# Graph convolution: edge-weighted messages summed per node, gated residual node update

A Trainium2 kernel in raw Bass, and a series of changes to it. Each change is traced through the code, then its result is given.

A node phase normalises 3125 node rows, writes a product table to DRAM and prepares windows, raw rows and a cleared `agg`. The main block then walks 104 groups of four 128-edge tiles as 26 iterations of four slots: Pool gathers table rows into `gath`, PE runs the hidden, weight and scatter matmuls, ACT applies Silu and seeds the weight banks, and DVE forms the products and adds each window into `agg`. Three iterations behind, node tiles of 125 rows are turned into output by PE, ACT and DVE, and are stored by SP and ACT. In PSUM, banks 0 and 1 hold the hidden values, 2 to 5 the weights and 6 and 7 the scattered sums, and `o_ps[0]` sits in the upper columns of bank 7. Within the block, counting semaphores order the engines.

## The inputs

The reference program's inputs, by name, type and shape:

~~~text
x: float32 [3125, 160]
src: int32 [53125]
dst: int32 [53125]
edge_attr_4: float32 [53125, 4]
edge_attr_8: float32 [53125, 8]
L0_gnn_W1_s: float32 [64, 64]
L0_gnn_W1_v: float32 [32, 32]
L0_gnn_fc_w1: float32 [8, 64]
L0_gnn_fc_b1: float32 [64]
L0_gnn_fc_w2: float32 [64, 192]
L0_gnn_fc_b2: float32 [192]
L0_gnn_W2_s: float32 [96, 96]
L0_gnn_W2_v: float32 [96, 32]
L0_gnn_Wsc_s: float32 [64, 96]
L0_gnn_Wsc_v: float32 [32, 32]
~~~

## The kernel

This version passes the check below. Parts that the changes do not touch are left out, as marked.

~~~python
from contextlib import ExitStack
import concourse.bass as bass
from concourse import mybir
F32 = mybir.dt.float32
I32 = mybir.dt.int32
ALU = mybir.AluOpType
ACT = mybir.ActivationFunctionType
AX = mybir.AxisListType
N = 3125
E = 53125
D = 160
S0, V0, NC = 64, 32, 3
VD = V0 * NC
NB, HID, WN = 8, 64, 192
TE = 128
QT = 4
NQ = -(-E // (TE * QT))
NT = NQ * QT
EP = NT * TE
SLOTS = 4
NI = NQ // SLOTS
WIN = 12
AC = 4
NTN = 125
NN = N // NTN
WIDE = 112
G = 5
NG = NN // G
LEAD = 3
EPS = 1e-5
DVE_CLEAR = 5120
WARM_NODES = 17
PC = 320
RAW_FROM, RAW_TO = 1, NI - 1
NR = RAW_TO - RAW_FROM
RG = 6
HEAD_RAW = 3
assert NR % RG == 0
NS, ROWS = 6, 32
SLOW_FROM = NI - NS
NA, ACT_ROWS = 3, 18
ACT_FROM = NI - NA
LAST = E - (NT - 1) * TE
FETCHED = [((SLOW_FROM + m) * SLOTS + 1) * QT + QT - 1 for m in range(NS)] + [
    ((ACT_FROM + m) * SLOTS + 2) * QT + QT - 1 for m in range(NA)] + [NT - 1]
assert 0 < LAST <= ROWS and FETCHED[-1] == ((NI - 1) * SLOTS + SLOTS - 1) * QT + QT - 1
assert NI * SLOTS == NQ and NN * NTN == N and NG * G == NN and NI - LEAD == NN - 2
def build(nc, x, src_raw, src_t, src_q, dst_t, dst_q, sh_t, emb_t, w1s, w1v, fc1, fb1, fc2, fb2, w2s, w2v, wscs, wscv, out):
    ctx = ExitStack()
    with ctx:
        def sb(name, shape, dt=F32):
            return ctx.enter_context(nc.sbuf_tensor(name, shape, dt))
        def sem(name):
            return ctx.enter_context(nc.semaphore(name))
# ... lines 55 to 75 left out
        M = sb("M", [128, QT, WIN])
        S = sb("S", [128, 2, QT, WIN, 4])
# ... lines 78 to 81 left out
        ps = ctx.enter_context(nc.psum_tensor("ps", [128, 8, 512], F32))
# ... lines 83 to 94 left out
        table = nc.dram_tensor("table", [N, D], F32, kind="Internal").ap()
# ... lines 96 to 98 left out
        def vec(ap):
            return ap.rearrange("p (m c) -> p c m", c=NC)
        tmp = ctx.enter_context(ExitStack())
        def sbt(name, shape, dt=F32):
            return tmp.enter_context(nc.sbuf_tensor(name, shape, dt))
# ... lines 104 to 146 left out
        TABLE_IN = 32 * len(stores)
        def hT_ps(t):
            return ps[0:VD, t % 4, 0:2 * NTN].rearrange("p (a n) -> p a n", a=2)
        def prod_ps(t):
            return ps[0:NTN, 4 + (t // 2) % 3, 256 * (t % 2):256 * (t % 2) + S0 + 128]
        minb_ps, most_ps = ps[:, 7, 0:NT], ps[0:1, 3, 0:NQ]
        def pair_ps(k):
            return ps[0:NTN, 4 + k % 3, :].rearrange("p (t d) -> p t d", d=256)[:, :, 0:D]
        def node_sp(sp):
            sp.dma_start(raw_i[:, :], src_raw).then_inc(s_rawi, 16)
            for g in range(NG):
                for lo, hi in ((0, WIDE), (WIDE, NTN)):
                    sp.dma_start(x_sb[lo:hi, g * G:g * G + G, :], xv[lo:hi, g * G:g * G + G, :]).then_inc(s_x[g], 16)
            sp.dma_start(src_sb[:, :], src_t).then_inc(s_src, 16)
            sp.dma_start(dq[:, :, :], dst_q).then_inc(s_dq, 16)
            sp.dma_start(dst_sb[:, :], dst_t).then_inc(s_idx, 16)
            for m, t in enumerate(FETCHED):
                sp.dma_start(slow_i[:, m * TE:m * TE + TE], src_q[t:t + 1, :]).then_inc(s_slow, 16)
            sp.dma_start(sh_sb[:, :, :], sh_t).then_inc(s_idx, 16)
            sp.wait_ge(s_oz, 1)
            for dst, w in other_loads:
                sp.dma_start(dst, w).then_inc(s_wo, 16)
            for t0, t1, pairs in stores:
                sp.wait_ge(s_sb, pairs)
                for lo, hi in ((0, WIDE), (WIDE, NTN)):
                    sp.dma_start(tablev[lo:hi, t0:t1, :], prod[lo:hi, t0:t1, :]).then_inc(s_tabw, 16)
            sp.wait_ge(s_spread, 1)
# ... lines 174 to 194 left out
        def node_act(act):
# ... lines 196 to 210 left out
            def products(k):
                t1 = min(2 * k + 2, NN)
                act.wait_ge(s_prod, t1)
                nc.scalar.copy(prod[:, 2 * k:t1, :], pair_ps(k)[:, 0:t1 - 2 * k, :]).then_inc(s_sb, 1)
            def clear(lo, hi):
                nc.scalar.copy(agg[:, lo:hi], zero[:, 0:1].broadcast_to([128, hi - lo])).then_inc(s_cact, 1)
            def std(g):
                act.wait_ge(s_stat, g + 1)
                sl = slice(g * G, g * G + G)
                nc.scalar.activation(rstd[:, sl], meanvar[:, sl, 1], ACT.Sqrt, bias=eps[0:NTN, 0:1]).then_inc(s_std, 1)
            def raw_std(g):
                act.wait_ge(s_rmv, g + 1)
                sl = slice(g * RG, g * RG + RG)
                nc.scalar.activation(raw_rstd[:, sl], raw_mv[:, sl, 1], ACT.Sqrt, bias=eps[:, 0:1]).then_inc(s_rstd2, 1)
# ... lines 225 to 238 left out
        def node_dve(dve):
            chain = [0]
            def link(ins):
                chain[0] += 1
                ins.then_inc(s_dve, 1)
                dve.wait_ge(s_dve, chain[0])
# ... lines 245 to 253 left out
            def scale_and_bias(g):
                sl = slice(g * G, g * G + G)
                dve.wait_ge(s_std, g + 1)
                link(nc.vector.reciprocal(rstd[:, sl], rstd[:, sl]))
                nc.vector.scalar_tensor_tensor(nmr[:, sl], meanvar[:, sl, 0], -1.0, rstd[:, sl],
                                               ALU.mult, ALU.mult).then_inc(s_rstd, 1)
                dve.wait_ge(s_rstd, g + 1)
            def normalised(g):
                for t in range(g * G, g * G + G):
                    nc.vector.tensor_scalar(z_sb[:, t, :], x_sb[:, t, :], rstd[:, t:t + 1], nmr[:, t:t + 1],
                                            ALU.mult, ALU.add).then_inc(s_z, 1)
            def minima():
                dve.wait_ge(s_dq, 16)
                dve.wait_ge(s_iota, 1)
                nc.vector.tensor_reduce(dmax[:, :], dq[:, :, :], AX.X, ALU.max)
                link(nc.vector.tensor_reduce(dmin[:, :], dq[:, :, :], AX.X, ALU.min))
                link(nc.vector.scalar_tensor_tensor(early[:, :], dmin[:, :], -float(SLOTS),
                                                    qrow[:, :].broadcast_to([NQ, QT]), ALU.mult, ALU.add))
                nc.vector.tensor_tensor(spread[:, :], dmax[:, :], dmin[:, :], ALU.subtract)
                link(nc.vector.tensor_scalar(early[:, :], early[:, :], float(NTN * (SLOTS * (LEAD - 1) - 2)), float(WIN),
                                             ALU.is_gt, ALU.mult))
                link(nc.vector.tensor_tensor(spread[:, :], spread[:, :], early[:, :], ALU.add))
                nc.vector.tensor_tensor(diag[:, :, :], dmin[:, :].unsqueeze(1).broadcast_to([NQ, NQ, QT]),
                                        ident[0:NQ, 0:NQ].unsqueeze(2).broadcast_to([NQ, NQ, QT]), ALU.mult)
                nc.vector.tensor_reduce(most[:, :], spread[:, :], AX.X, ALU.max).then_inc(s_mm, 1)
            def output_weights():
                dve.wait_ge(s_wo, 16 * len(other_loads))
                dve.wait_ge(s_wn, 16 * len(node_loads))
                nc.vector.tensor_tensor(w_own[:, :, :], w_v_in[:, 1, :].unsqueeze(1).broadcast_to([VD, NC, V0]),
                                        own_c[:, :].unsqueeze(2).broadcast_to([VD, NC, V0]), ALU.mult)
                for ap, k in ((wo_v[:, :], c), (wo_s[0:96, :], c), (wo_s[96:128, :], c * 3.0 ** -0.5)):
                    nc.vector.tensor_scalar_mul(ap, ap, k)
            def raw_moments(g):
                dve.wait_ge(s_raw[g], 16 * RG)
                for r in range(g * RG, g * RG + RG):
                    nc.vector.bn_stats(raw_stats[:, r, :], raw[:, r, :]).then_inc(s_rstat, 1)
                dve.wait_ge(s_rstat, g * RG + RG)
                for r in range(g * RG, g * RG + RG):
                    ins = nc.vector.bn_aggr(raw_mv[:, r, :], raw_stats[:, r, :])
                ins.then_inc(s_rmv, 1)
            def raw_scale(g):
                sl = slice(g * RG, g * RG + RG)
                dve.wait_ge(s_rstd2, g + 1)
                nc.vector.reciprocal(raw_rstd[:, sl], raw_rstd[:, sl])
                nc.vector.tensor_copy(raw_mean[:, sl], raw_mv[:, sl, 0]).then_inc(s_rinv, 1)
            def windows():
                dve.wait_ge(s_idx, 32)
                dve.wait_ge(s_minb, 1)
                nc.vector.scalar_tensor_tensor(dstrel[:, 0:NT], dst_sb[:, :], float(WIN), minb_ps,
                                               ALU.add, ALU.subtract)
                nc.vector.tensor_scalar_add(base[:, :], minb_ps[0:1, :], -float(WIN)).then_inc(s_base, 1)
            def passes_needed():
                dve.wait_ge(s_row, 1)
                link(nc.vector.tensor_reduce(widest[:, :], most_ps, AX.X, ALU.max))
                nc.vector.tensor_scalar_add(widest_i[:, :], widest[:, :], 1.0).then_inc(s_spread, 1)
                dve.wait_ge(s_base, 1)
                dve.wait_ge(s_spread, 1)
            nc.vector.memset(zero[:, :], 0.0).then_inc(s_zero, 1)
            nc.vector.memset(eps[:, :], EPS).then_inc(s_zero, 1)
            nc.vector.memset(ps[64:96, 0:4, 0:2 * NTN], 0.0)
            nc.vector.memset(ps[64:96, 0, 2 * TE:3 * TE], 0.0).then_inc(s_pz, 1)
            nc.vector.memset(ones[:, :], 1.0).then_inc(s_ones, 1)
            nc.vector.memset(w_s[S0:VD, :], 0.0)
# ... lines 317 to 319 left out
            link(nc.vector.tensor_reduce(own_c[:, :], ident[0:VD, 0:VD].rearrange("p (m c) -> p c m", c=NC),
                                         AX.X, ALU.add))
            nc.vector.tensor_scalar_mul(own_c[:, :], own_c[:, :], b).then_inc(s_own, 1)
            tile_stats(0)
            mean_and_variance(0)
            for g in range(NG):
                if g + 1 < NG:
                    tile_stats(g + 1)
                    mean_and_variance(g + 1)
                scale_and_bias(g)
                normalised(g)
            minima()
            raw_moments(0)
            windows()
            passes_needed()
            output_weights()
            for g in range(1, HEAD_RAW):
                raw_moments(g)
            nc.vector.memset(agg[:, 0:DVE_CLEAR], 0.0).then_inc(s_clear, 1)
            for g in range(HEAD_RAW):
                raw_scale(g)
            dve.wait_ge(s_rinv, HEAD_RAW)
            dve.wait_ge(s_clear, 1)
            dve.wait_ge(s_iota, 2)
            dve.wait_ge(s_cact, 1)
        def node_pe(pe):
            pe.wait_ge(s_ident, 2)
            for _ in range(WARM_NODES):
                nc.tensor.matmul(ps[:, 7, 0:128], ident[:, :], ident[:, :], start=True, stop=True)
            pe.wait_ge(s_pz, 1)
            for t in range(NN + 2):
# ... lines 351 to 357 left out
                if t >= 2:
# ... lines 359 to 365 left out
                    nc.tensor.matmul(prod_ps(u)[:, S0:S0 + 128], hT[:, u, 1, :], w_tab[:, :],
                                     start=True, stop=True).then_inc(s_prod, 1)
            pe.wait_ge(s_ones, 1)
            pe.wait_ge(s_mm, 1)
            nc.tensor.matmul(minb_ps, ones[:, :], diag.rearrange("p q t -> p (q t)"),
                             start=True, stop=True).then_inc(s_minb, 1)
            nc.tensor.transpose(most_ps, most[:, :], ident[0:NQ, 0:NQ]).then_inc(s_row, 1)
            pe.wait_ge(s_hTsb, NN)
# ... lines 374 to 378 left out
        P = sb("P", [128, 2, QT, PC])
# ... lines 380 to 399 left out
        def hid_ps(u):
            return ps[:, u % 2, 0:2 * TE]
# ... lines 402 to 407 left out
            if u == 2 and isinstance(i, int) and i >= ACT_FROM:
                return whole - 16 * (i - ACT_FROM + 1)
            if u < SLOTS - 1 or isinstance(i, int) and i < RAW_FROM:
                return whole
            return i * (16 * QT - 16) + 16 * (QT + RAW_FROM - 1)
        def w_ps(u):
            return ps[:, 2 + 2 * (u % 2):4 + 2 * (u % 2), :].rearrange("p b (j w) -> p (b j) w", j=2)
        def out_ps(u):
            return ps[:, 6 + u % 2, 0:QT * WIN * AC].rearrange("p (j n c) -> p j n c", j=QT, c=AC)
        def last_ps(j):
            lo = WIN * AC * (j % 2) * (j < 2)
            return ps[:, (2, 2, 3, 7)[j], lo:lo + WIN * AC].rearrange("p (n c) -> p n c", c=AC)
        o_ps = [ps[0:NTN, 7, 2 * TE:2 * TE + WN], ps[0:NTN, 1, 0:WN], ps[0:NTN, 0, 0:WN]]
        def of(t):
            return 0 if not isinstance(t, int) or t < NN - 2 else t - (NN - 3)
        node_sp(nc.sync)
        node_pool(nc.gpsimd)
        node_act(nc.scalar)
        node_dve(nc.vector)
        node_pe(nc.tensor)
        end = nc.values_load(widest_i[0:1, 0:1], min_val=1, max_val=N + WIN,
                             skip_runtime_bounds_check_because="dst lies in [0, N)")
        def passes():
            with nc.Block() as block:
                @block.sync
                def _(sp):
                    def embeddings(i, u):
                        q = i * SLOTS + u
                        if i > 0:
                            sp.wait_ge(p_hidps, q - SLOTS + 2)
                        sp.dma_start(emb[0:2 * NB, u:u + 2, :], emb_t[:, q * 2 * TE:(q + 2) * 2 * TE].rearrange(
                            "p (u e) -> p u e", u=2)).then_inc(p_emb[u // 2], 16)
                    def store(t):
                        sp.wait_ge(n_res, t + 1)
                        sp.dma_start(out[bass.ds(t * NTN, NTN), :], res[of(t)][:, :]).then_inc(n_out, 16)
                    def fetch(m, p, r):
                        sp.dma_start(slow[p:p + 1, m, :], table[bass.ds(r, 1), :]).then_inc(p_slow[m], 16)
                    def indices(n0, n1):
                        return nc.values_load_multi_w_load_instructions(
                            slow_i[0:1, n0:n1], engines=[mybir.EngineType.SP], min_val=0, max_val=N - 1,
                            skip_runtime_bounds_check_because="src lies in [0, N)")[1]
                    for i in range(NI):
                        n0 = ROWS * (i - 1)
                        n1 = min(n0 + ROWS, NS * TE)
                        for u in range(SLOTS):
                            if u % 2 == 0:
                                embeddings(i, u)
                            if i == 1 and u == 0:
                                sp.wait_ge(s_slow, 16 * len(FETCHED))
                                sp.wait_ge(s_tabw, TABLE_IN)
                            if 0 <= n0 < n1:
                                if u == 0:
# ... lines 460 to 466 left out
                            if i > LEAD and u == SLOTS - 1:
                                store(i - LEAD - 1)
                    store(NN - 3)
                    store(NN - 2)
                    sp.wait_ge(n_res, NN)
                    sp.dma_start(out[N - NTN:N - NTN + WIDE, :], res[2][0:WIDE, :]).then_inc(n_out, 16)
                    sp.wait_ge(n_out, 16 * NN + 16)
                @block.gpsimd
                def _(pool):
                    pool.wait_ge(s_tabw, TABLE_IN)
                    for q in range(NQ):
                        u = q % SLOTS
                        if q >= SLOTS:
                            pool.wait_ge(p_prod, q - SLOTS + 1)
                            pool.wait_ge(p_w, q - 1)
                        raw_tile = u == SLOTS - 1 and q // SLOTS >= RAW_FROM
                        slow_tile = u == 1 and q // SLOTS >= SLOW_FROM or u == 2 and q // SLOTS >= ACT_FROM
                        for j in range(QT - raw_tile - slow_tile):
                            t = q * QT + j
                            arrived = p_gath[u] if q < NQ - 1 else p_last[j]
                            nc.gpsimd.indirect_dma_start(
                                gath[:, u, j, :], None, table,
                                bass.IndirectOffsetOnAxis(ap=src_sb[:, t:t + 1], axis=0)).then_inc(arrived, 16)
                    for u in range(SLOTS):
                        pool.wait_ge(p_gath[u], landed(NI - 1 - u // (SLOTS - 1), u))
                    for j in range(QT - 1):
                        pool.wait_ge(p_last[j], 16)
                @block.scalar
                def _(act):
                    def node_columns(t, added):
# ... lines 497 to 501 left out
                        nc.scalar.copy(hTt.rearrange("p a n -> p (a n)"),
                                       hT_flat[:, bass.ds(t * (2 * NTN), 2 * NTN)]).then_inc(n_cols, 1)
                    def node_tile(t):
                        k = of(t)
                        act.wait_ge(n_ps, t + 1)
                        if not (isinstance(t, int) and (t == 0 or k)):
                            act.wait_ge(n_out, t * 16)
                        nc.scalar.activation(gates[k][:, :], o_ps[k][:, S0:96], ACT.Silu)
                        nc.scalar.activation(res[k][:, 0:S0], o_ps[k][:, 0:S0], ACT.Silu).then_inc(n_act, 1)
                    def step(i, u, tile=None):
                        q = i * SLOTS + u
                        act.wait_ge(p_hidps, q + 1)
                        if not (isinstance(i, int) and q < 2):
                            act.wait_ge(p_w, q - 1)
                        ins = nc.scalar.activation(hid[:, u % 2, :, :].rearrange("p g e -> p (g e)"), hid_ps(u), ACT.Silu,
                                                   bias=fb1_sb[:, 0:1])
                        if i >= SLOW_FROM and u == 0:
                            act.wait_ge(p_slow[i - SLOW_FROM], 16 * TE)
                            act.wait_ge(p_prod, q - 2)
                            ins = nc.scalar.copy(gath[:, 1, QT - 1, :], slow[:, i - SLOW_FROM, :])
                        if i >= ACT_FROM and u == 1:
                            act.wait_ge(p_slow[NS + i - ACT_FROM], 16 * TE)
                            act.wait_ge(p_prod, q - 2)
                            ins = nc.scalar.copy(gath[:, 2, QT - 1, :], slow[:, NS + i - ACT_FROM, :])
                        if i >= RAW_TO and u == 2:
                            act.wait_ge(p_slow[NS + NA], 16 * LAST)
                            act.wait_ge(p_prod, q - 2)
                            ins = nc.scalar.copy(gath[:, SLOTS - 1, QT - 1, :], slow[:, NS + NA, :])
                        with_raw = RAW_FROM <= i < RAW_TO
                        if with_raw and u == 0:
                            ins = nc.scalar.copy(hrT[:, :, :], rawT_ps)
                        if with_raw and u == 2:
                            act.wait_ge(p_prod, q - 2)
                            ins = nc.scalar.copy(gath[:, SLOTS - 1, QT - 1, :], raw_ps)
                        ins.then_inc(p_hid, 1)
                        if isinstance(i, int) and i == 0 and u < 2:
                            act.wait_ge(p_prime, 2 * u + 2)
                        else:
                            act.wait_ge(p_prod, q - 1)
                        nc.scalar.copy(w_ps(u)[:, :, 0:WN],
                                       fb2_sb[:, :].unsqueeze(1).broadcast_to([128, QT, WN])).then_inc(p_seed, 1)
                        if tile is not None and u == 0:
                            node_columns(tile, q * QT - 2 * QT)
                        if tile is not None and u == 1:
                            node_tile(tile)
                        if 1 <= i:
                            fetch_rows(i, u)
                    rows = []
                    def fetch_rows(i, u):
# ... lines 551 to 560 left out
                                max_val=N - 1, skip_runtime_bounds_check_because="src lies in [0, N)")[1]
                        for n in range(n0 + ACT_ROWS * u // SLOTS, min(n0 + ACT_ROWS * (u + 1) // SLOTS, n1)):
                            m, p = NS + n // TE, n % TE
                            act.dma_start(slow[p:p + 1, m, :], table[bass.ds(rows[n - n0], 1), :]).then_inc(p_slow[m], 16)
                    def raw_std(g):
                        act.wait_ge(p_rmv, g - HEAD_RAW + 1)
                        sl = slice(g * RG, g * RG + RG)
                        nc.scalar.activation(raw_rstd[:, sl], raw_mv[:, sl, 1], ACT.Sqrt,
                                             bias=eps[:, 0:1]).then_inc(p_rstd, 1)
                    for i in range(LEAD + 1):
                        for u in range(SLOTS):
                            step(i, u, i - LEAD if i >= LEAD else None)
                        if i == 1:
                            for g in range(HEAD_RAW, NR // RG):
                                raw_std(g)
                    for i in range(LEAD + 1, NI):
                        for u in range(SLOTS):
                            step(i, u, i - LEAD)
                    node_columns(NN - 2, (NQ - 2) * QT)
                    node_tile(NN - 2)
                    node_tile(NN - 1)
                    act.wait_ge(n_res, NN)
                    act.dma_start(out[N - NTN + WIDE:N, :], res[2][WIDE:NTN, :]).then_inc(n_out, 16)
                @block.vector
                def _(dve):
# ... lines 586 to 588 left out
                    dve.wait_ge(p_win, 1)
                    nc.vector.tensor_scalar_mul(base_i[:, :], base[:, :], float(AC)).then_inc(p_win, 1)
                    dve.wait_ge(p_win, 2)
                    def matches(q):
                        t = q * QT
                        if not (isinstance(q, int) and q == 0):
                            dve.wait_ge(p_S, q)
                        nc.vector.tensor_tensor(M[:, :, :], iota[:, :].unsqueeze(1).broadcast_to([128, QT, WIN]),
                                                dstrel[:, bass.ds(t, QT)].unsqueeze(2).broadcast_to([128, QT, WIN]),
                                                ALU.is_equal).then_inc(p_M, 1)
                    def selectors(q, u):
                        dve.wait_ge(p_M, q + 1)
                        nc.vector.tensor_tensor(
                            S[:, u % 2, :, :, :], M[:, :, :].unsqueeze(3).broadcast_to([128, QT, WIN, 4]),
                            sh_sb[:, bass.ds(q * QT, QT), :].unsqueeze(2).broadcast_to([128, QT, WIN, 4]),
                            ALU.mult).then_inc(p_S, 1)
                    def products(i, q, u):
                        dve.wait_ge(p_gath[u], landed(i, u))
                        dve.wait_ge(p_w, q + 1)
                        w, g, pu = w_ps(u), gath[:, u, :, :], P[:, u % 2, :, :]
                        nc.vector.tensor_tensor(pu[:, :, 0:128].rearrange("p j (a m) -> p j a m", a=2),
                                                w[:, :, 0:128].rearrange("p j (a m) -> p j a m", a=2),
                                                g[:, :, 0:S0].unsqueeze(2).broadcast_to([128, QT, 2, S0]), ALU.mult)
                        for a in range(2):
                            lo = 128 + V0 * a
                            ins = nc.vector.tensor_tensor(
                                pu[:, :, 128:PC].rearrange("p j (c a m) -> p j c a m", c=NC, a=2)[:, :, :, a, :],
                                w[:, :, lo:lo + V0].unsqueeze(2).broadcast_to([128, QT, NC, V0]),
                                g[:, :, S0:D].rearrange("p j (c m) -> p j c m", c=NC), ALU.mult)
                        ins.then_inc(p_prod, 1)
                    def last_products(j):
                        u = SLOTS - 1
                        if j < QT - 1:
                            dve.wait_ge(p_last[j], 16)
                        dve.wait_ge(p_w, NQ)
                        w, g, pj = w_ps(u)[:, j, :], gath[:, u, j, :], P[:, u % 2, j, :]
                        nc.vector.tensor_tensor(
                            pj[:, 0:128].rearrange("p (a m) -> p a m", a=2),
                            w[:, 0:128].rearrange("p (a m) -> p a m", a=2),
                            g[:, 0:S0].unsqueeze(1).broadcast_to([128, 2, S0]), ALU.mult)
                        nc.vector.tensor_tensor(
                            pj[:, 128:PC].rearrange("p (c a m) -> p c a m", c=NC, a=2),
                            w[:, 128:WN].rearrange("p (a m) -> p a m", a=2).unsqueeze(1).broadcast_to([128, NC, 2, V0]),
                            g[:, S0:D].rearrange("p (c m) -> p c m", c=NC).unsqueeze(2).broadcast_to([128, NC, 2, V0]),
                            ALU.mult).then_inc(p_prod, 1)
                    def columns(q):
                        return nc.values_load_multi_w_load_instructions(
                            base_i[0:1, bass.ds(q * QT, QT)], engines=[mybir.EngineType.DVE], min_val=0,
                            max_val=(N - 1) * AC, skip_runtime_bounds_check_because="base is clamped to [0, N)")[1]
                    def add_windows(q, u, cols, more=True, tile=None):
                        dve.wait_ge(p_out, q + 1)
                        for j in range(QT):
                            if more and j == 0:
                                matches(q + 2)
                            if more and j == 1:
                                selectors(q + 2, u)
                            if tile is not None and j == 0:
                                dve.wait_ge(n_act, tile + 1)
                            if not (isinstance(q, int) and q == 0 and j == 0):
                                dve.wait_ge(p_agg, q * QT + j)
                            a = agg[:, bass.ds(cols[j], WIN * AC)]
                            nc.vector.tensor_tensor(a, out_ps(u)[:, j, :, :].rearrange("p n c -> p (n c)"), a,
                                                    ALU.add).then_inc(p_agg, 1)
                    def last_add(j, col):
                        dve.wait_ge(p_out, NQ + max(j, 1))
                        dve.wait_ge(p_agg, NT - QT + j)
                        a = agg[:, bass.ds(col, WIN * AC)]
                        nc.vector.tensor_tensor(a, last_ps(j).rearrange("p n c -> p (n c)"), a, ALU.add).then_inc(p_agg, 1)
                    def with_input(t):
                        if not (isinstance(t, int) and (t == 0 or of(t))):
                            dve.wait_ge(n_res, t)
                        nc.vector.scalar_tensor_tensor(xh[of(t)][:, :], z_flat[:, bass.ds(t * D, D)], 0.0,
                                                       x_flat[:, bass.ds(t * D, D)], ALU.max, ALU.add).then_inc(
                                                           n_xlast if of(t) else n_xh, 1)
                    def gated(t):
                        dve.wait_ge(n_act, t + 1)
                        g = gates[of(t)][:, :].unsqueeze(1).broadcast_to([NTN, NC, V0])
                        v = o_ps[of(t)][:, 96:192].rearrange("p (c m) -> p c m", c=NC)
                        nc.vector.tensor_tensor(vec(res[of(t)][:, S0:D]), v, g, ALU.mult).then_inc(n_gate, 1)
                    def residual(t):
                        if of(t):
                            dve.wait_ge(n_xlast, of(t))
                        else:
                            dve.wait_ge(n_xh, t + 1)
                        dve.wait_ge(n_gate, t + 1)
                        r = res[of(t)][:, :]
                        nc.vector.tensor_tensor(r, r, xh[of(t)][:, :], ALU.add).then_inc(n_res, 1)
                    def raw_moments(g):
                        dve.wait_ge(s_raw[g], 16 * RG)
                        for r in range(g * RG, g * RG + RG):
                            nc.vector.bn_stats(raw_stats[:, r, :], raw[:, r, :]).then_inc(p_rstat, 1)
                        dve.wait_ge(p_rstat, (g - HEAD_RAW + 1) * RG)
                        for r in range(g * RG, g * RG + RG):
                            ins = nc.vector.bn_aggr(raw_mv[:, r, :], raw_stats[:, r, :])
                        ins.then_inc(p_rmv, 1)
                    def raw_scale(g):
                        sl = slice(g * RG, g * RG + RG)
                        dve.wait_ge(p_rstd, g - HEAD_RAW + 1)
                        nc.vector.reciprocal(raw_rstd[:, sl], raw_rstd[:, sl])
                        nc.vector.tensor_copy(raw_mean[:, sl], raw_mv[:, sl, 0]).then_inc(p_rinv, 1)
                        dve.wait_ge(p_rinv, g - HEAD_RAW + 1)
                    def raw_rows(i):
                        r = i - RAW_FROM
# ... lines 692 to 697 left out
                                                       ALU.max, ALU.mult).then_inc(p_rh, 1)
                    def step(i, u, tile=None):
                        q = i * SLOTS + u
                        if isinstance(i, int) and q < 2:
                            matches(q)
                            selectors(q, u)
                        else:
                            cols = columns(q - 2)
                            if tile is not None and u == 0:
                                dve.wait_ge(n_cols, tile + 1)
                            if isinstance(i, int) and q == NQ - 1:
                                return last(tile, u, cols)
                            add_windows(q - 2, u, cols, tile=tile if u == 1 else None)
                        products(i, q, u)
                        if tile is not None:
                            if u == 1:
                                gated(tile)
                                with_input(tile)
                        if u == 0 and not (isinstance(i, int) and (i < RAW_FROM - 1 or i + 1 >= RAW_TO)):
                            if not (isinstance(i, int) and i < RAW_FROM):
                                dve.wait_ge(p_hidps, q + 1)
                            raw_rows(i + 1)
                        if tile is not None:
                            if u == 3:
                                residual(tile)
                            if u == 3 and isinstance(i, int) and i == NI - 2:
                                with_input(NN - 2)
                                with_input(NN - 1)
                    def last(tile, u, third):
                        cols, rest = columns(NQ - 2), columns(NQ - 1)
                        add_windows(NQ - 3, u, third)
                        last_products(0)
                        residual(tile)
                        last_products(1)
                        dve.wait_ge(n_cols, NN - 1)
                        add_windows(NQ - 2, SLOTS - 2, cols, more=False)
                        last_products(2)
                        last_products(3)
                        for j in range(QT):
                            last_add(j, rest[j])
                        gated(NN - 2)
                        residual(NN - 2)
                        gated(NN - 1)
                        residual(NN - 1)
                    for i in range(LEAD + 1):
                        for u in range(SLOTS):
                            step(i, u, i - LEAD if i >= LEAD else None)
                            if i == 1 and u < NR // RG - HEAD_RAW:
                                raw_moments(HEAD_RAW + u)
                            if i == 2 and u < NR // RG - HEAD_RAW:
                                raw_scale(HEAD_RAW + u)
                    with dve.Fori(LEAD + 1, SLOW_FROM) as i:
                        for u in range(SLOTS):
                            step(i, u, i - LEAD)
                    for i in range(SLOW_FROM, NI):
                        for u in range(SLOTS):
                            step(i, u, i - LEAD)
                    dve.wait_ge(p_agg, NT)
                @block.tensor
                def _(pe):
                    def prime(bank):
                        nc.tensor.matmul(ps[:, bank, 0:256 + WN], x_flat[:, 0:128], x_flat[:, 0:256 + WN],
                                         start=True, stop=True).then_inc(p_prime, 1)
                    def hidden(i, q, u):
                        with_raw = not (isinstance(i, int) and (i < RAW_FROM or i >= RAW_TO))
                        if with_raw and u == 0:
                            pe.wait_ge(p_rh, i - RAW_FROM + 1)
                        pe.wait_ge(p_emb[u // 2], (i + 1) * 16)
                        if not (isinstance(q, int) and q < 2):
                            pe.wait_ge(p_hid, q - 1)
                        ins = nc.tensor.matmul(hid_ps(u), fc1_sb[:, :], emb[:, u, :], start=True, stop=True)
                        if with_raw and u == 0:
                            nc.tensor.transpose(rawT_ps[0:S0, 0, :], hr[:, 0:S0], ident[:, :])
                            ins = nc.tensor.transpose(rawT_ps[:, 1, :], hr[:, S0:D], ident[:, :])
                        if with_raw and u == 2:
                            nc.tensor.matmul(raw_ps[:, 0:S0], hrT[0:S0, 0, :], w_s[0:S0, 0:S0], start=True, stop=True)
                            ins = nc.tensor.matmul(raw_ps[:, S0:D], hrT[:, 1, :], w_tab[:, 0:VD], start=True, stop=True)
                        ins.then_inc(p_hidps, 1)
                    def weights(q, u):
                        pe.wait_ge(p_hid, q + 1)
                        pe.wait_ge(p_seed, q + 1)
                        for g in range(2):
                            ins = nc.tensor.matmul(w_ps(u)[:, 2 * g:2 * g + 2, 0:WN], hid[:, u % 2, g, :], fc2_sb[:, :, :],
                                                   start=False, stop=True, skip_group_check=True)
                        ins.then_inc(p_w, 1)
                    def scatter_tile(pj, sj, oj):
                        nc.tensor.matmul(oj[0:64, :, 0:3], pj[:, 64:128], sj[:, :, 1:4], start=True, stop=True)
# ... lines 785 to 790 left out
                    def scatter(q, u):
                        pe.wait_ge(p_prod, q + 1)
                        pe.wait_ge(p_S, q + 1)
                        if not (isinstance(q, int) and q < 2):
                            pe.wait_ge(p_agg, (q - 1) * QT)
                        for j in range(QT):
                            ins = scatter_tile(P[:, u % 2, j, :], S[:, u % 2, j, :, :], out_ps(u)[:, j, :, :])
                        ins.then_inc(p_out, 1)
                    def last_scatter(j):
                        u = SLOTS - 1
                        pe.wait_ge(p_prod, NQ + j)
                        if j == 0:
                            pe.wait_ge(p_S, NQ)
                        if j == 3:
                            pe.wait_ge(p_agg, NT - 2 * QT)
                        scatter_tile(P[:, u % 2, j, :], S[:, u % 2, j, :, :], last_ps(j)).then_inc(p_out, 1)
                    def own_part(o, h0, h1):
                        nc.tensor.matmul(o[:, 0:96], h0, w_s[:, S0:], start=True, stop=False, skip_group_check=True)
                        nc.tensor.matmul(o[:, 96:192], h1, w_own.rearrange("p c k -> p (c k)"),
                                         start=False, stop=False, skip_group_check=True)
                    def sums_part(o, sums):
                        nc.tensor.matmul(o[:, 0:96], sums[3], wo_s[:, :], start=False, stop=False, skip_group_check=True)
                        for k in range(NC):
                            ins = nc.tensor.matmul(o[:, 96 + V0 * k:96 + V0 * (k + 1)], sums[k][0:VD, :], wo_v[:, :],
                                                   start=False, stop=(k == NC - 1), skip_group_check=True)
                        ins.then_inc(n_ps, 1)
                    def node_tile(t):
                        pe.wait_ge(n_cols, t + 1)
                        if not (isinstance(t, int) and t == 0):
                            pe.wait_ge(n_gate, t)
                        own_part(o_ps[of(t)], hTt[:, 0, :], hTt[:, 1, :])
                        sums_part(o_ps[of(t)], [aggT[:, k, :] for k in range(AC)])
                    def step(i, u, tile=None):
                        q = i * SLOTS + u
                        first = isinstance(i, int) and i == 0
                        if u < SLOTS - 1:
                            hidden(i, q + 1, u + 1)
                        elif not (isinstance(i, int) and i == NI - 1):
                            hidden(i + 1, q + 1, 0)
                        if not (first and u < 1):
                            weights(q - 1, u - 1)
                        if not (first and u < 2):
                            if tile is not None and u == 3:
                                pe.wait_ge(n_gate, tile + 1)
                            scatter(q - 2, u)
                        if tile is not None and u == 1:
                            node_tile(tile)
                    hidden(0, 0, 0)
                    for i in range(LEAD + 1):
                        for u in range(SLOTS):
                            if i == 0 and u < 2:
                                prime(2 + 2 * u)
                                prime(3 + 2 * u)
                            step(i, u, i - LEAD if i >= LEAD else None)
                    with pe.Fori(LEAD + 1, RAW_TO - 1) as i:
                        for u in range(SLOTS):
                            step(i, u, i - LEAD)
                    for i in range(RAW_TO - 1, NI):
                        for u in range(SLOTS):
                            step(i, u, i - LEAD)
                    weights(NQ - 1, SLOTS - 1)
                    scatter(NQ - 2, 0)
                    own_part(o_ps[2], hT[:, NN - 1, 0, :], hT[:, NN - 1, 1, :])
                    last_scatter(0)
                    last_scatter(1)
                    node_tile(NN - 2)
                    last_scatter(2)
                    last_scatter(3)
                    pe.wait_ge(p_agg, NT)
                    sums_part(o_ps[2], [agg_v[:, N - NTN:N, k] for k in range(AC)])
            nums = [s.num for s in pass_sems]
            assert max(nums) - min(nums) + 1 == len(nums)
# ... lines 863 to 867 left out
def kernel(**inputs):
# ... lines 869 to 896 left out
    aps = [nc.dram_tensor(k, v.shape, mybir.dt.from_np(v.dtype), kind="ExternalInput").ap() for k, v in arrays.items()]
    o = nc.dram_tensor("out", (N, D), F32, kind="ExternalOutput").ap()
# ... lines 899 to 902 left out
~~~

## The check

Each version is built for the chip and then run in the instruction-level simulator with its race detector on. The run must end, and the outputs must be finite and agree with the reference within bounds. A version can fail by a data race (a PSUM bank conflict among them), a semaphore race, a deadlock, NaN or inf, wrong values, a read of memory that it has not written, or a refusal by the build. The simulator fills memory that was never written with NaN and refuses most reads of bytes that still belong to an earlier tile.

## Change 1, to the kernel above

~~~diff
--- before.py
+++ after.py
@@ -28,13 +28,13 @@
 NG = NN // G
 LEAD = 3
 EPS = 1e-5
-DVE_CLEAR = 5120
+DVE_CLEAR = 8192
 WARM_NODES = 17
 PC = 320
 RAW_FROM, RAW_TO = 1, NI - 1
 NR = RAW_TO - RAW_FROM
 RG = 6
-HEAD_RAW = 3
+HEAD_RAW = 2
 assert NR % RG == 0
 NS, ROWS = 6, 32
 SLOW_FROM = NI - NS
@@ -329,13 +329,12 @@
                 scale_and_bias(g)
                 normalised(g)
             minima()
-            raw_moments(0)
             windows()
             passes_needed()
             output_weights()
-            for g in range(1, HEAD_RAW):
+            nc.vector.memset(agg[:, 0:DVE_CLEAR], 0.0).then_inc(s_clear, 1)
+            for g in range(HEAD_RAW):
                 raw_moments(g)
-            nc.vector.memset(agg[:, 0:DVE_CLEAR], 0.0).then_inc(s_clear, 1)
             for g in range(HEAD_RAW):
                 raw_scale(g)
             dve.wait_ge(s_rinv, HEAD_RAW)
@@ -417,7 +416,7 @@
         def last_ps(j):
             lo = WIN * AC * (j % 2) * (j < 2)
             return ps[:, (2, 2, 3, 7)[j], lo:lo + WIN * AC].rearrange("p (n c) -> p n c", c=AC)
-        o_ps = [ps[0:NTN, 7, 2 * TE:2 * TE + WN], ps[0:NTN, 1, 0:WN], ps[0:NTN, 0, 0:WN]]
+        o_ps = [ps[0:NTN, 1, 2 * TE:2 * TE + WN], ps[0:NTN, 1, 2 * TE:2 * TE + WN], ps[0:NTN, 0, 0:WN]]
         def of(t):
             return 0 if not isinstance(t, int) or t < NN - 2 else t - (NN - 3)
         node_sp(nc.sync)
@@ -476,9 +475,9 @@
                     pool.wait_ge(s_tabw, TABLE_IN)
                     for q in range(NQ):
                         u = q % SLOTS
-                        if q >= SLOTS:
-                            pool.wait_ge(p_prod, q - SLOTS + 1)
-                            pool.wait_ge(p_w, q - 1)
+                        if q >= SLOTS and q % 2 == 0:
+                            pool.wait_ge(p_prod, q - SLOTS + 2)
+                            pool.wait_ge(p_w, q)
                         raw_tile = u == SLOTS - 1 and q // SLOTS >= RAW_FROM
                         slow_tile = u == 1 and q // SLOTS >= SLOW_FROM or u == 2 and q // SLOTS >= ACT_FROM
                         for j in range(QT - raw_tile - slow_tile):
@@ -570,7 +569,7 @@
                     for i in range(LEAD + 1):
                         for u in range(SLOTS):
                             step(i, u, i - LEAD if i >= LEAD else None)
-                        if i == 1:
+                        if i == 0:
                             for g in range(HEAD_RAW, NR // RG):
                                 raw_std(g)
                     for i in range(LEAD + 1, NI):
@@ -635,15 +634,13 @@
                         return nc.values_load_multi_w_load_instructions(
                             base_i[0:1, bass.ds(q * QT, QT)], engines=[mybir.EngineType.DVE], min_val=0,
                             max_val=(N - 1) * AC, skip_runtime_bounds_check_because="base is clamped to [0, N)")[1]
-                    def add_windows(q, u, cols, more=True, tile=None):
+                    def add_windows(q, u, cols, more=True):
                         dve.wait_ge(p_out, q + 1)
                         for j in range(QT):
                             if more and j == 0:
                                 matches(q + 2)
                             if more and j == 1:
                                 selectors(q + 2, u)
-                            if tile is not None and j == 0:
-                                dve.wait_ge(n_act, tile + 1)
                             if not (isinstance(q, int) and q == 0 and j == 0):
                                 dve.wait_ge(p_agg, q * QT + j)
                             a = agg[:, bass.ds(cols[j], WIN * AC)]
@@ -707,12 +704,13 @@
                                 dve.wait_ge(n_cols, tile + 1)
                             if isinstance(i, int) and q == NQ - 1:
                                 return last(tile, u, cols)
-                            add_windows(q - 2, u, cols, tile=tile if u == 1 else None)
+                            add_windows(q - 2, u, cols)
                         products(i, q, u)
                         if tile is not None:
                             if u == 1:
+                                with_input(tile)
+                            if u == 2:
                                 gated(tile)
-                                with_input(tile)
                         if u == 0 and not (isinstance(i, int) and (i < RAW_FROM - 1 or i + 1 >= RAW_TO)):
                             if not (isinstance(i, int) and i < RAW_FROM):
                                 dve.wait_ge(p_hidps, q + 1)
@@ -742,9 +740,9 @@
                     for i in range(LEAD + 1):
                         for u in range(SLOTS):
                             step(i, u, i - LEAD if i >= LEAD else None)
+                            if i == 0 and u < NR // RG - HEAD_RAW:
+                                raw_moments(HEAD_RAW + u)
                             if i == 1 and u < NR // RG - HEAD_RAW:
-                                raw_moments(HEAD_RAW + u)
-                            if i == 2 and u < NR // RG - HEAD_RAW:
                                 raw_scale(HEAD_RAW + u)
                     with dve.Fori(LEAD + 1, SLOW_FROM) as i:
                         for u in range(SLOTS):
@@ -818,8 +816,8 @@
                         pe.wait_ge(n_cols, t + 1)
                         if not (isinstance(t, int) and t == 0):
                             pe.wait_ge(n_gate, t)
-                        own_part(o_ps[of(t)], hTt[:, 0, :], hTt[:, 1, :])
-                        sums_part(o_ps[of(t)], [aggT[:, k, :] for k in range(AC)])
+                        own_part(o_ps[0], hTt[:, 0, :], hTt[:, 1, :])
+                        sums_part(o_ps[0], [aggT[:, k, :] for k in range(AC)])
                     def step(i, u, tile=None):
                         q = i * SLOTS + u
                         first = isinstance(i, int) and i == 0
@@ -830,8 +828,6 @@
                         if not (first and u < 1):
                             weights(q - 1, u - 1)
                         if not (first and u < 2):
-                            if tile is not None and u == 3:
-                                pe.wait_ge(n_gate, tile + 1)
                             scatter(q - 2, u)
                         if tile is not None and u == 1:
                             node_tile(tile)
~~~

The change moves o_ps[0] and o_ps[1] to the upper columns of PSUM bank 1, drops the related n_act and n_gate waits, delays gated to u == 2, pairs the Pool waits and shifts the raw moment groups. Two things are to be checked: whether hid_ps matmuls in bank 1 stay clear of unread o_ps values, and whether the paired p_prod and p_w waits protect each gath slot and can be met.

`hid_ps(u)` is bank `u % 2`, columns 0 to 255, and `o_ps[0]` is now bank 1, columns 256 to 447, so no bytes overlap. At i = 3, PE's u = 0 step issues the hidden matmul of q = 13 into bank 1, and ACT's `Silu` of q = 13 reads it. PE's u = 1 step waits for `p_hid` and `p_seed` at 13, then in `node_tile(0)` for `n_cols` at 1, raised in ACT's step for q = 12. The scatter waits concern q = 11 and earlier. All can be met before that `Silu` has read, so `own_part` may write bank 1 during the read.

The Trainium skill, "PSUM — Partial Sum Buffer", counts this as a collision even at disjoint columns. The hidden matmul of q = 15 has the same fault against ACT's `o_ps[0]` reads, but stands behind `node_tile` on PE.

For Pool, `p_prod` at q - 2 covers the readers q - 4 and q - 3, and `p_w` at q needs only gathers already issued. The fault is in bank 1.

Verdict: it fails with a data race.

Result: the version failed with a data race.

~~~text
PsumBankConflict: PSUM bank conflict (core 0): PE WRITE(ps) and the earlier Activation READ(ps) both use PSUM bank 1, partitions 0-31, and nothing orders them: the earlier instruction is Activation instruction #132 and engine PE is only synchronized with Activation instructions through #127. Two engines may not access one 2048-byte PSUM bank within the same 32-partition quadrant at the same time, reads included and whether or not their bytes overlap (here partitions 0-127 on Activation and 0-124 on PE): the bank is one single-ported RAM per partition and the hardware does not arbitrate. On trn2 the NEFF runs to completion and NRT reports TRAINIUM_NC_ERROR_TYPE_PSUM_COLLISION (NRT_EXEC_COMPLETED_WITH_ERR, code 1004), a colliding read can return corrupted data and a colliding Activation or DVE write is mostly dropped; measured for every pairing of a PE write, an Activation read or write and a DVE read or write in one block, clean across quadrants and across banks. Order the two with a semaphore wait, or put them on different banks. (neuron-cc's scheduler fences such pairs, in a pass concourse does not run; Tile serializes the accesses to each PSUM bank.)
[cut]
~~~

## Change 2, to the kernel above

~~~diff
--- before.py
+++ after.py
@@ -28,13 +28,13 @@
 NG = NN // G
 LEAD = 3
 EPS = 1e-5
-DVE_CLEAR = 5120
+DVE_CLEAR = 8192
 WARM_NODES = 17
 PC = 320
 RAW_FROM, RAW_TO = 1, NI - 1
 NR = RAW_TO - RAW_FROM
 RG = 6
-HEAD_RAW = 3
+HEAD_RAW = 2
 assert NR % RG == 0
 NS, ROWS = 6, 32
 SLOW_FROM = NI - NS
@@ -329,13 +329,12 @@
                 scale_and_bias(g)
                 normalised(g)
             minima()
-            raw_moments(0)
             windows()
             passes_needed()
             output_weights()
-            for g in range(1, HEAD_RAW):
+            nc.vector.memset(agg[:, 0:DVE_CLEAR], 0.0).then_inc(s_clear, 1)
+            for g in range(HEAD_RAW):
                 raw_moments(g)
-            nc.vector.memset(agg[:, 0:DVE_CLEAR], 0.0).then_inc(s_clear, 1)
             for g in range(HEAD_RAW):
                 raw_scale(g)
             dve.wait_ge(s_rinv, HEAD_RAW)
@@ -476,9 +475,9 @@
                     pool.wait_ge(s_tabw, TABLE_IN)
                     for q in range(NQ):
                         u = q % SLOTS
-                        if q >= SLOTS:
-                            pool.wait_ge(p_prod, q - SLOTS + 1)
-                            pool.wait_ge(p_w, q - 1)
+                        if q >= SLOTS and q % 2 == 0:
+                            pool.wait_ge(p_prod, q - SLOTS + 2)
+                            pool.wait_ge(p_w, q)
                         raw_tile = u == SLOTS - 1 and q // SLOTS >= RAW_FROM
                         slow_tile = u == 1 and q // SLOTS >= SLOW_FROM or u == 2 and q // SLOTS >= ACT_FROM
                         for j in range(QT - raw_tile - slow_tile):
@@ -570,7 +569,7 @@
                     for i in range(LEAD + 1):
                         for u in range(SLOTS):
                             step(i, u, i - LEAD if i >= LEAD else None)
-                        if i == 1:
+                        if i == 0:
                             for g in range(HEAD_RAW, NR // RG):
                                 raw_std(g)
                     for i in range(LEAD + 1, NI):
@@ -707,7 +706,7 @@
                                 dve.wait_ge(n_cols, tile + 1)
                             if isinstance(i, int) and q == NQ - 1:
                                 return last(tile, u, cols)
-                            add_windows(q - 2, u, cols, tile=tile if u == 1 else None)
+                            add_windows(q - 2, u, cols)
                         products(i, q, u)
                         if tile is not None:
                             if u == 1:
@@ -742,9 +741,9 @@
                     for i in range(LEAD + 1):
                         for u in range(SLOTS):
                             step(i, u, i - LEAD if i >= LEAD else None)
+                            if i == 0 and u < NR // RG - HEAD_RAW:
+                                raw_moments(HEAD_RAW + u)
                             if i == 1 and u < NR // RG - HEAD_RAW:
-                                raw_moments(HEAD_RAW + u)
-                            if i == 2 and u < NR // RG - HEAD_RAW:
                                 raw_scale(HEAD_RAW + u)
                     with dve.Fori(LEAD + 1, SLOW_FROM) as i:
                         for u in range(SLOTS):
~~~

The change clears more of agg on DVE, moves the raw moment groups, pairs the Pool waits and no longer passes tile to add_windows. Two things are to be checked: whether DVE's reads of out_ps(1) in bank 7 stay ordered against the PE writes and ACT reads of o_ps[0] there, and whether raw_moments, raw_std and raw_scale meet in one order on both engines.

`out_ps(u)` is bank `6 + u % 2`, columns 0 to 191, so `out_ps(1)` shares bank 7 with `o_ps[0]` at columns 256 to 447. In PE's u = 1 step, `scatter(q - 2, u)` raises `p_out` to q - 1 and `node_tile(tile)` follows, writing `o_ps[0]`. ACT then waits for `n_ps`, reads bank 7 and raises `n_act`.

On DVE, `add_windows(q - 2, u, cols)` leaves `tile` at None, so `dve.wait_ge(n_act, tile + 1)` is never issued there. At i = 3, q = 13, it waits for `p_out` at 12 and for its own `p_S`, `p_M` and `p_agg`, and reads `out_ps(1)`. `gated` waits for `n_act` only after `products`. The reads can therefore run beside the matmuls of `node_tile(0)`, which the Trainium skill, "PSUM — Partial Sum Buffer", names a collision whatever the columns.

The raw groups agree: DVE brings `p_rmv` to 2 after q = 0 and q = 1, ACT runs `raw_std` for groups 2 and 3 after q = 3, and `raw_scale` waits for `p_rstd` in i = 1.

Verdict: it fails with a data race.

Result: the version failed with a data race.

~~~text
PsumBankConflict: PSUM bank conflict (core 0): DVE READ(ps) and the earlier PE WRITE(ps) both use PSUM bank 7, partitions 0-31, and nothing orders them: the earlier instruction is PE instruction #422 and engine DVE is only synchronized with PE instructions through #416. Two engines may not access one 2048-byte PSUM bank within the same 32-partition quadrant at the same time, reads included and whether or not their bytes overlap (here partitions 0-124 on PE and 0-127 on DVE): the bank is one single-ported RAM per partition and the hardware does not arbitrate. On trn2 the NEFF runs to completion and NRT reports TRAINIUM_NC_ERROR_TYPE_PSUM_COLLISION (NRT_EXEC_COMPLETED_WITH_ERR, code 1004), a colliding read can return corrupted data and a colliding Activation or DVE write is mostly dropped; measured for every pairing of a PE write, an Activation read or write and a DVE read or write in one block, clean across quadrants and across banks. Order the two with a semaphore wait, or put them on different banks. (neuron-cc's scheduler fences such pairs, in a pass concourse does not run; Tile serializes the accesses to each PSUM bank.)
[cut]
~~~

## Change 3, to the kernel above

~~~diff
--- before.py
+++ after.py
@@ -28,13 +28,13 @@
 NG = NN // G
 LEAD = 3
 EPS = 1e-5
-DVE_CLEAR = 5120
+DVE_CLEAR = 8192
 WARM_NODES = 17
 PC = 320
 RAW_FROM, RAW_TO = 1, NI - 1
 NR = RAW_TO - RAW_FROM
 RG = 6
-HEAD_RAW = 3
+HEAD_RAW = 2
 assert NR % RG == 0
 NS, ROWS = 6, 32
 SLOW_FROM = NI - NS
@@ -329,13 +329,12 @@
                 scale_and_bias(g)
                 normalised(g)
             minima()
-            raw_moments(0)
             windows()
             passes_needed()
             output_weights()
-            for g in range(1, HEAD_RAW):
+            nc.vector.memset(agg[:, 0:DVE_CLEAR], 0.0).then_inc(s_clear, 1)
+            for g in range(HEAD_RAW):
                 raw_moments(g)
-            nc.vector.memset(agg[:, 0:DVE_CLEAR], 0.0).then_inc(s_clear, 1)
             for g in range(HEAD_RAW):
                 raw_scale(g)
             dve.wait_ge(s_rinv, HEAD_RAW)
@@ -476,9 +475,9 @@
                     pool.wait_ge(s_tabw, TABLE_IN)
                     for q in range(NQ):
                         u = q % SLOTS
-                        if q >= SLOTS:
-                            pool.wait_ge(p_prod, q - SLOTS + 1)
-                            pool.wait_ge(p_w, q - 1)
+                        if q >= SLOTS and q % 2 == 0:
+                            pool.wait_ge(p_prod, q - SLOTS + 2)
+                            pool.wait_ge(p_w, q)
                         raw_tile = u == SLOTS - 1 and q // SLOTS >= RAW_FROM
                         slow_tile = u == 1 and q // SLOTS >= SLOW_FROM or u == 2 and q // SLOTS >= ACT_FROM
                         for j in range(QT - raw_tile - slow_tile):
@@ -570,7 +569,7 @@
                     for i in range(LEAD + 1):
                         for u in range(SLOTS):
                             step(i, u, i - LEAD if i >= LEAD else None)
-                        if i == 1:
+                        if i == 0:
                             for g in range(HEAD_RAW, NR // RG):
                                 raw_std(g)
                     for i in range(LEAD + 1, NI):
@@ -711,8 +710,9 @@
                         products(i, q, u)
                         if tile is not None:
                             if u == 1:
+                                with_input(tile)
+                            if u == 2:
                                 gated(tile)
-                                with_input(tile)
                         if u == 0 and not (isinstance(i, int) and (i < RAW_FROM - 1 or i + 1 >= RAW_TO)):
                             if not (isinstance(i, int) and i < RAW_FROM):
                                 dve.wait_ge(p_hidps, q + 1)
@@ -742,9 +742,9 @@
                     for i in range(LEAD + 1):
                         for u in range(SLOTS):
                             step(i, u, i - LEAD if i >= LEAD else None)
+                            if i == 0 and u < NR // RG - HEAD_RAW:
+                                raw_moments(HEAD_RAW + u)
                             if i == 1 and u < NR // RG - HEAD_RAW:
-                                raw_moments(HEAD_RAW + u)
-                            if i == 2 and u < NR // RG - HEAD_RAW:
                                 raw_scale(HEAD_RAW + u)
                     with dve.Fori(LEAD + 1, SLOW_FROM) as i:
                         for u in range(SLOTS):
~~~

The change enlarges the DVE share of the agg clear, moves the raw moment groups, pairs the Pool waits and runs gated(tile) at u == 2 instead of u == 1. Two things are to be checked: whether PE's n_gate wait before scatter at u == 3 can always be met by gated, and whether the Pool's p_w wait for q is reached without any gather still to be issued.

PE's u = 3 step issues the next iteration's hidden call, if there is one, and the weights of 4i + 2, and only then waits for `n_gate` at tile + 1. `gated(tile)` now follows the products of 4i + 2, which wait for `p_w` at 4i + 3, raised by those weights. Ahead of it, `add_windows` needs `p_out` at 4i + 1, from PE's u = 2 scatter into bank 6. The `n_act` count comes from ACT's `node_tile` at u = 1, behind PE's own. All of this precedes PE's wait, so the wait is met, and scatter enters bank 7 only after `gated` has read it.

At even q, Pool waits for `p_w` at q, so for the weights of q - 1, whose seed waits for `p_prod` at q - 2: products through q - 3. For q = 4i + 4, PE first passes the `n_gate` wait, which needs the products of q - 2. For q = 4i + 2, the weights stand in PE's u = 2 step, ahead of that wait. Gathers through q - 1 are already issued, so no needed gather is behind the wait.

Verdict: it passes the check.

Result: the version passed the check.

## Change 4, to the kernel above

~~~diff
--- before.py
+++ after.py
@@ -476,8 +476,8 @@
                     pool.wait_ge(s_tabw, TABLE_IN)
                     for q in range(NQ):
                         u = q % SLOTS
-                        if q >= SLOTS:
-                            pool.wait_ge(p_prod, q - SLOTS + 1)
+                        if q >= SLOTS and q % 2 == 0:
+                            pool.wait_ge(p_prod, q - SLOTS + 2)
                             pool.wait_ge(p_w, q - 1)
                         raw_tile = u == SLOTS - 1 and q // SLOTS >= RAW_FROM
                         slow_tile = u == 1 and q // SLOTS >= SLOW_FROM or u == 2 and q // SLOTS >= ACT_FROM
~~~

The change makes the Pool queue wait only at even q, for one more count of p_prod and an unchanged count of p_w. Two things are to be checked: whether the gather of an odd q overwrites its gath slot only after products has read the earlier contents, and whether the larger p_prod count at even q is reached using gathers already issued.

Group q uses slot q % 4, last read by `products` of q - 4. At even q, Pool waits for `p_prod` at q - 4 + 2 = q - 2, and each group before 103 raises `p_prod` once, on the last of its three reads, so groups 0 to q - 3 have been read. That covers q - 4, whose slot q takes, and q - 3, whose slot q + 1 takes. For q = 6 the count is 4: slots 2 and 3 were last read by groups 2 and 3. The last odd group, 103, follows the wait of 102 for a count of 100, and slot 3 was last read by group 99.

Reaching q - 2 needs `products` of q - 3, which waits for its own gather and for `p_w` at q - 2. The seed behind those weights waits for `p_prod` at q - 4. The remaining wait, `p_w` at q - 1, needs the weights of q - 2, whose seed waits for `p_prod` at q - 3. Gathers through q - 1 stand earlier on Pool's queue, so both counts are reached without any later gather.

Verdict: it passes the check.

Result: the version passed the check.

## Change 5, on top of change 3

~~~diff
--- before.py
+++ after.py
@@ -710,9 +710,8 @@
                         products(i, q, u)
                         if tile is not None:
                             if u == 1:
+                                gated(tile)
                                 with_input(tile)
-                            if u == 2:
-                                gated(tile)
                         if u == 0 and not (isinstance(i, int) and (i < RAW_FROM - 1 or i + 1 >= RAW_TO)):
                             if not (isinstance(i, int) and i < RAW_FROM):
                                 dve.wait_ge(p_hidps, q + 1)
@@ -835,19 +834,17 @@
                             scatter(q - 2, u)
                         if tile is not None and u == 1:
                             node_tile(tile)
-                    hidden(0, 0, 0)
                     for i in range(LEAD + 1):
                         for u in range(SLOTS):
                             if i == 0 and u < 2:
                                 prime(2 + 2 * u)
                                 prime(3 + 2 * u)
                             step(i, u, i - LEAD if i >= LEAD else None)
-                    with pe.Fori(LEAD + 1, RAW_TO - 1) as i:
+                    with pe.Fori(LEAD + 1, RAW_TO) as i:
                         for u in range(SLOTS):
                             step(i, u, i - LEAD)
-                    for i in range(RAW_TO - 1, NI):
-                        for u in range(SLOTS):
-                            step(i, u, i - LEAD)
+                    for u in range(SLOTS):
+                        step(RAW_TO, u, RAW_TO - LEAD)
                     weights(NQ - 1, SLOTS - 1)
                     scatter(NQ - 2, 0)
                     own_part(o_ps[2], hT[:, NN - 1, 0, :], hT[:, NN - 1, 1, :])
~~~

The change returns gated to u == 1, removes the opening hidden(0, 0, 0) call and extends the PE Fori by one iteration, leaving one unrolled iteration after it. Two things are to be checked: whether every q, from the first, has a hidden call that fills hid_ps and advances p_hidps, and whether every p_rh count that hidden waits for inside the Fori is reached by raw_rows.

PE's step passes q + 1 to `hidden`, so `step(0, 0)` calls `hidden(0, 1, 1)`, and `hidden(0, 0, 0)` was the only call for q = 0. `hidden(0, 1, 1)` writes bank 1 and raises `p_hidps` to 1. ACT's step for q = 0 waits for exactly that count and reads `hid_ps(0)`: bank 0, 128 partitions, columns 0 to 255. The first block matmul into that region, for q = 2, waits for `p_hid` at 1, which ACT raises after the read. The node phase's `hT_ps` view of bank 0 spans only partitions 0 to 95 and columns 0 to 249, and its memsets there touch partitions 64 to 95. The first `Silu` therefore reads PSUM that was never written.

The Fori now runs i to 24. Its index is no Python int, so at u = 3 `hidden` for iteration 25 keeps `with_raw` true and waits for `p_rh` at 25, while DVE calls `raw_rows` for iterations 1 to 24 only. That wait could never be met, but it lies in iteration 24, and the unwritten read is in iteration 0.

Verdict: it reads memory that it has not written, or goes out of bounds.

Result: the version read memory that it had not written, or went out of bounds.

~~~text
RuntimeError: Attempt to read data for psum tensor ps (id: 1) accessed memory that's partially uninitialized
~~~
